# A change to a kernel

A Trainium2 kernel in raw Bass. Each change is traced through the code before it is run; then its result is given, and at the end why.

## The inputs

The reference program's inputs, by name, type and shape:

~~~text
L0_attn_x: float32 [8, 512, 256]
L0_attn_Wq: float32 [256, 256]
L0_attn_bq: float32 [256]
L0_attn_Wk: float32 [256, 256]
L0_attn_bk: float32 [256]
L0_attn_Wv: float32 [256, 256]
L0_attn_bv: float32 [256]
L0_attn_Wo: float32 [256, 256]
L0_attn_bo: float32 [256]
L0_ffn_w_gate: float32 [704, 256]
L0_ffn_w_up: float32 [704, 256]
L0_ffn_w_down: float32 [256, 704]
L1_attn_W_qkvz: float32 [256, 4096]
L1_attn_W_ba: float32 [256, 16]
L1_attn_conv_w: float32 [3072, 1, 4]
L1_attn_dt_bias: float32 [8]
L1_attn_A_log: float32 [8]
L1_attn_norm_weight: float32 [128]
L1_attn_W_out: float32 [1024, 256]
L1_ffn_fast_b: float32 [16, 16]
L1_ffn_w_fc: float32 [1024, 256]
L1_ffn_w_proj: float32 [256, 1024]
L1_ffn_u: float32 [1024, 16]
L1_ffn_v: float32 [16, 256]
L1_ffn_gate: float32 []
~~~

## The kernel

This version passes the check below. Parts that the changes do not touch are left out, as marked.

~~~python
from contextlib import ExitStack
import concourse.bass as bass
from concourse import mybir
from concourse.bass import ds
F32 = mybir.dt.float32
F32R = mybir.dt.float32r
I32 = mybir.dt.int32
BF16 = mybir.dt.bfloat16
ACT = mybir.ActivationFunctionType
ALU = mybir.AluOpType
AX = mybir.AxisListType
P = 128
B, N, D = 8, 512, 256
TPS = N // P
NT = B * TPS
DC = D // P
# ... lines 17 to 29 left out
    def sem(self, name):
        handle = self.nc.alloc_semaphore(name=f"{self.name}_{name}")
        self.sems.append(handle)
        return handle
# ... lines 34 to 48 left out
def attention(nc, sems, x, X, C, prep, ffn, Wq, bq, Wk, bk, Wv, bv, Wo, bo):
    H = 16
    DK = D // H
# ... lines 52 to 57 left out
    W = TPS * P
# ... lines 59 to 66 left out
    I = ffn[0].shape[0]
# ... lines 68 to 71 left out
    with ExitStack() as ctx:
        st = Stage(nc, ctx, sems, "at")
        sb, bank, sem = st.sb, st.bank, st.sem
# ... lines 75 to 82 left out
        xT = sb("xT", [P, DC, W])
# ... lines 84 to 106 left out
        (pq_mm, pk_mm, xt_mm, v_mm, wo_mm, nt_mm, s_mm, sta_mm, stb_mm, pv_mm) = (
            sem(n) for n in ("pq_mm", "pk_mm", "xt_mm", "v_mm", "wo_mm", "nt_mm", "s_mm", "sta_mm", "stb_mm", "pv_mm"))
        (qs_done, ks_done, xt_act, xt_dve, v_done, max_done, q2_done, add_done, expa_done, expb_done, sel_pool, pm_pool, ob_done, ri_done, ot_done) = (
            sem(n) for n in ("qs_done", "ks_done", "xt_act", "xt_dve", "v_done", "max_done", "q2_done", "add_done", "expa_done", "expb_done", "sel_pool",
                             "pm_pool", "ob_done", "ri_done", "ot_done"))
# ... lines 112 to 114 left out
        xb_done, y_done, st_done, mv_done, eps_done, rstd_done, ln_done = (
# ... lines 116 to 118 left out
        def has(u):
            return 0 <= u < UNITS
        def seq(b):
            return 0 <= b < B
# ... lines 123 to 125 left out
        first, last = -4 * TPS, (UNITS + 3) * TPS
# ... lines 127 to 132 left out
        with nc.Block() as block:
# ... lines 134 to 304 left out
            def _(dve):
# ... lines 306 to 310 left out
                def weight_step(n):
# ... lines 312 to 318 left out
                    def spread(ap):
                        return ap.unsqueeze(2).broadcast_to([rows, nb, FBLK])
# ... lines 321 to 324 left out
                    if j == 0:
                        ins = nc.vector.tensor_reduce(amax_, by_block(x_), AX.X, ALU.max, apply_absolute_value=True)
                    if j == 1:
                        ins = nc.vector.tensor_scalar(sc_, amax_, 1.0 / 6.0, 1e-12, ALU.mult, ALU.max)
                    if j == 2:
                        ins = nc.vector.reciprocal(rs_, sc_)
                    if j == 3:
                        ins = nc.vector.tensor_scalar(rs2_, rs_, 1.0 - 2.0 ** -23, None, ALU.mult)
                    if j == 4:
                        ins = nc.vector.tensor_tensor(by_block(v_), by_block(x_), spread(rs2_), ALU.mult)
                    if j == 5:
                        ins = nc.vector.tensor_scalar(e_.bitcast(I32), v_.bitcast(I32), 0x7F800000, None, ALU.bitwise_and)
                    if j == 6:
                        ins = nc.vector.tensor_scalar(e_, e_, 1.0, None, ALU.max)
                    if j == 7:
                        ins = nc.vector.scalar_tensor_tensor(g_, e_, 1.5 * 2.0 ** 22, v_, ALU.mult, ALU.add)
                    if j == 8:
                        ins = nc.vector.scalar_tensor_tensor(x_, e_, -1.5 * 2.0 ** 22, g_, ALU.mult, ALU.add)
                    if j == 9:
                        ins = nc.vector.tensor_tensor(by_block(x_), by_block(x_), spread(sc_), ALU.mult)
# ... lines 345 to 564 left out
def fp4_ffn(nc, sems, X, C, prep, w_gate, w_up, w_down):
    I = w_gate.shape[0]
# ... lines 567 to 580 left out
    with ExitStack() as ctx:
        st = Stage(nc, ctx, sems, "ff")
        sb, bank, sem = st.sb, st.bank, st.sem
# ... lines 584 to 607 left out
        yc_done, y_done, st_done, mv_done, eps_done, rstd_done, nb_done, ln_done = (
# ... lines 609 to 816 left out
def ternary_weights(prep, hidden):
    M, half = hidden // P, hidden // P * D
# ... lines 819 to 821 left out
def delta_rule(nc, sems, X, C, prep, ffn, W_qkvz, W_ba, conv_w, dt_bias, A_log, norm_weight, W_out):
    H, DK, CK = 8, P, 64
    CPT = P // CK
    NCH = N // CK
    CONVK = conv_w.shape[2]
    LEVELS = 6
    W = TPS * P
    HP = H // 2
    EPS = 1e-6
    G_, EG_, KF_, BETA_ = range(4)
    with ExitStack() as ctx:
        st = Stage(nc, ctx, sems, "gd")
        sb, bank, sem = st.sb, st.bank, st.sem
        ident = C["ident"]
        E2 = range(2)
# ... lines 837 to 845 left out
        maskc, identc = sb("maskc", [P, CK]), sb("identc", [P, CK])
# ... lines 847 to 849 left out
        mL = [sb(f"mL{l}", [P, TPS, CK], I32) for l in range(LEVELS - 1)]
        xT = sb("xT", [P, DC, W])
# ... lines 852 to 866 left out
        wh = sb("wh", [P, DC, 2, 4 * DK])
# ... lines 868 to 879 left out
            xTp = [xT, pre.sb("xT", [P, DC, W])]
# ... lines 881 to 1040 left out
        PQ = [[sb(f"PQ{e}{i}", [P, TPS, CPT, 2, CK]) for i in range(2)] for e in E2]
        kT, vT = [sb(f"kT{e}", [P, W]) for e in E2], [sb(f"vT{e}", [P, W]) for e in E2]
        zz = [sb(f"zz{i}", [P, 2, TPS, DK]) for i in range(2)]
        KK = [[sb(f"KK{e}{i}", [P, TPS, DK]) for i in range(2)] for e in E2]
        AT = [[sb(f"AT{e}{i}", [P, TPS, CK]) for i in range(2)] for e in E2]
        KE, VV = [sb(f"KE{e}", [P, TPS, DK]) for e in E2], [sb(f"VV{e}", [P, TPS, DK]) for e in E2]
        NTm, U, L, ZS = ([sb(f"{n}{e}", [P, TPS, CK]) for e in E2] for n in ("NT", "U", "L", "ZS"))
        V2, O = [sb(f"V2{e}", [P, 2, CPT, DK]) for e in E2], [sb(f"O{e}", [P, TPS, DK]) for e in E2]
        S = [sb(f"S{e}", [P, DK]) for e in E2]
# ... lines 1050 to 1052 left out
        hT = sb("hT", [P, H, W])
        y = sb("y", [P, TPS, D])
        stats, mv, rstd = sb("stats", [P, TPS, 6]), sb("mv", [P, TPS, 2]), sb("rstd", [P, TPS])
        A_, B_, F0, F1 = ([bk[e][i] for e in E2] for i in range(4))
        K_, Q_, V_, Z_ = 1, 0, 2, 3
        def per_head(*names):
            return [[sem(f"{n}{e}") for e in E2] for n in names]
        (kp_mm, zp_mm, qp_mm, vp_mm, k0_done, q0_done, v0_done, k_link, q_link, v_link, k_conv, q_conv, v_conv) = per_head(
            "kp_mm", "zp_mm", "qp_mm", "vp_mm", "k0_done", "q0_done", "v0_done", "k_link", "q_link", "v_link", "k_conv", "q_conv", "v_conv")
        k_silu, q_silu, v_silu, z_silu, k_diag, q_diag, ssk_done, ssq_done, gk_mm, gq_mm, qq_mm = per_head(
            "k_silu", "q_silu", "v_silu", "z_silu", "k_diag", "q_diag", "ssk_done", "ssq_done", "gk_mm", "gq_mm", "qq_mm")
        kt_mm, vt_mm, kk_done, vv_done, zw_done, gbl_done, gbm_done, e_done, nt_done, at_done, ui_done, idz_mm = per_head(
# ... lines 1065 to 1077 stand in the diff
        PAIRS = B * HP
        RS = NCH - 1
        gates4 = gates.rearrange("(b t h) n -> b h t n", b=B, h=H)
        def ge(eng, s, n):
            if n > 0:
                eng.wait_ge(s, n)
        def has(q):
            return 0 <= q < PAIRS
        def seq(q):
            return q // HP
        def head(q, e):
            return q % HP * 2 + e
        def column(f, q, e, t):
            return tab[:, f, seq(q) * TPS + t, head(q, e):head(q, e) + 1]
        def spread(f, q, e):
            return tab[:, f, seq(q) * TPS:(seq(q) + 1) * TPS, head(q, e)].unsqueeze(2).broadcast_to([P, TPS, DK])
# ... lines 1094 to 1099 left out
        def tiles(b_):
            return b_[:, :].rearrange("p (t n) -> p t n", t=TPS)
        def chunks(b_, half=0):
            return b_[:, half * TPS * CK:(half + 1) * TPS * CK].rearrange("p (t n) -> p t n", t=TPS)
        def rows(c):
            return slice(c * CK, (c + 1) * CK)
        def ends_seq(q):
            return has(q) and q % HP == HP - 1
        with nc.Block() as block:
            @block.sync
            def _(sp):
                def gates_in(f):
                    for e in E2:
                        ge(sp, at_done[e], f - 1)
                        src = gates4[seq(f), head(f, e), :, :]
                        for c in range(CPT):
                            sp.dma_start(gb[e][f % 2][rows(c), :, :], src[:, rows(c)].partition_broadcast(CK)).then_inc(gb_in[e][f % 2], 16)
# ... lines 1117 to 1131 left out
            def _(pool):
# ... lines 1133 to 1200 left out
                def row_scales(b):
# ... lines 1202 to 1204 left out
                    nc.gpsimd.tensor_tensor(rstd[:, :], rstd[:, :], mhalf[:, 0:TPS], ALU.pow).then_inc(rstd_done, 1)
# ... lines 1206 to 1224 left out
            def _(act):
                def first_tap(out, bank_, j, f, e, done):
                    nc.scalar.activation(out[:, :], bank_[:, :], ACT.Copy, scale=cw[:, j, head(f, e), CONVK - 1:CONVK]).then_inc(done, 1)
# ... lines 1228 to 1231 left out
                def values_first(f, e):
                    act.wait_ge(vp_mm[e], f + 1)
                    act.wait_ge(k_silu[e], f + 1)
                    first_tap(YK[e], F0[e], V_, f, e, v0_done[e])
                def queries_first(f, e):
                    act.wait_ge(qp_mm[e], f + 1)
                    ge(act, q_silu[e], f)
                    first_tap(YQ[e], F1[e], Q_, f, e, q0_done[e])
                def gate_out(f, i):
                    act.wait_ge(zp_mm[i], f + 1)
                    for e in E2:
                        ge(act, h_done[e], f - 1)
                    nc.scalar.activation(zz[f % 2][:, :, 2 * i:2 * i + 2, :].rearrange("p e t n -> p t e n"),
                                         F1[i][:, :].rearrange("p (t e n) -> p t e n", t=2, e=2), ACT.Silu).then_inc(z_silu[i], 1)
                def keys_out(f, e):
                    act.wait_ge(k_conv[e], f + 1)
# ... lines 1248 to 1253 stand in the diff
                    nc.scalar.activation(q_view(PQ[e][f % 2]), YQ[e][:, :].rearrange("p (t n) -> p t n", t=TPS), ACT.Silu).then_inc(q_silu[e], 1)
                def values_out(f, e):
                    act.wait_ge(v_conv[e], f + 1)
                    ge(act, vt_mm[e], f)
# ... lines 1258 to 1261 left out
                def heads_out(q, e):
                    act.wait_ge(ht_mm[e], q + 1)
                    ge(act, op_mm, seq(q) * TPS)
                    nc.scalar.copy(hT[:, head(q, e), :], B_[e][:, :]).then_inc(ht_out[e], 1)
                def squares(q, e, t):
                    act.wait_ge(o_done[e], q * TPS + t + 1)
                    ge(act, fac_done, q)
                    nc.scalar.activation(OS[e][:, :], O[e][:, t, :], ACT.Square, accum_out=ms[:, e, t:t + 1]).then_inc(ms_done[e], 1)
                def front(f, n):
# ... lines 1271 to 1273 left out
                    if n == 1:
                        keys_out(f, 0)
                    if n == 2:
                        gate_out(f, 0)
# ... lines 1278 to 1283 stand in the diff
                            decays(f + 1, 0)
                            decays(f + 1, 1)
                    if n == 7:
                        values_first(f, 1)
                    if n == 8:
                        queries_first(f, 0)
                act.wait_ge(xt_mm, 1)
                nc.scalar.copy(xT[:, 0, :], B_[0][:, :]).then_inc(xt_act, 1)
                decays(0, 0)
                decays(0, 1)
                for q in range(-1, PAIRS):
                    f = q + 1
                    for n in range(NCH + 1):
                        for e in E2:
                            m = n
                            if has(q) and 1 <= m < NCH:
                                c, t = m % CPT, m // CPT
                                act.wait_ge(p1_mm[e], q * RS + m)
                                ge(act, ht_mm[e], q)
                                nc.scalar.copy(O[e][rows(c), t, :], A_[e][rows(1 - c), 0:DK]).then_inc(o1_done[e], 1)
# ... lines 1304 to 1311 left out
                    for l in range(1, LEVELS):
                        for e in E2:
                            if has(f):
                                act.wait_ge(z_mm[e], f * (LEVELS - 1) + l)
                                nc.scalar.copy(ZS[e][:, :, :], chunks(A_[e])).then_inc(zs_done[e], 1)
                        if l == 1 and has(f):
                            queries_first(f, 1)
# ... lines 1319 to 1330 stand in the diff
                            nc.scalar.copy(xT[:, 0, :], B_[0][:, :]).then_inc(xt_act, 1)
                    if has(f):
# ... lines 1333 to 1340 stand in the diff
                    if s == 1:
                        dve.wait_ge(first, f + 1)
                    else:
                        dve.wait_ge(link, f * (CONVK - 2) + s - 1)
                    nc.vector.scalar_tensor_tensor(out[:, s:W], bank_[:, 0:W - s], cw[:, j, head(f, e), CONVK - 1 - s:CONVK - s], out[:, s:W],
                                                   ALU.mult, ALU.add).then_inc(link if s < CONVK - 1 else done, 1)
                def keys_tap(f, e, s):
                    tap(YK[e], F0[e], K_, f, e, s, k0_done[e], k_link[e], k_conv[e])
                def queries_tap(f, e, s):
# ... lines 1350 to 1359 stand in the diff
                    nc.vector.tensor_tensor(DG[e][:, :, :], bank_, wide(identc), ALU.mult).then_inc(diag, 1)
                    dve.wait_ge(diag, n)
                    nc.vector.tensor_reduce(ss[:, e, :], DG[e][:, :, :], AX.X, ALU.add).then_inc(done, 1)
                def key_norms(f, e):
                    dve.wait_ge(gk_mm[e], f + 1)
                    ge(dve, rk_done, f)
                    ge(dve, ssq_done[e], f)
                    squares(chunks(F1[e]), ssk, e, k_diag[e], f + 1, ssk_done[e])
                def query_norms(f, e):
# ... lines 1369 to 1371 left out
                    squares(chunks(F1[e], 1), ssq, e, q_diag[e], f + 1, ssq_done[e])
                def lower(f, e):
# ... lines 1374 to 1376 left out
                    ge(dve, z_mm[e], f * (LEVELS - 1))
                    for t in range(TPS):
                        last = nc.vector.scalar_tensor_tensor(NTm[e][:, t, :], F1[e][:, t * CK:(t + 1) * CK], cneg[f % 2][:, e, t:t + 1],
                                                              gb[e][f % 2][:, t, :], ALU.mult, ALU.mult)
                    last.then_inc(nt_done[e], 1)
                def first_level(f, e):
                    dve.wait_ge(nt_done[e], f + 1)
# ... lines 1384 to 1390 stand in the diff
                    if l < LEVELS - 1:
                        last = nc.vector.copy_predicated(side(L[e], l, 0), side(mL[l], l, 0), bank_side(A_[e], 0, l, 0))
                    last.then_inc(u_done[e], 1)
                def attention_rows(f, e):
                    dve.wait_ge(gq_mm[e], f + 1)
                    nc.vector.tensor_tensor(AT[e][f % 2][:, :, :], chunks(F1[e]), gb[e][f % 2][:, :, :], ALU.mult).then_inc(at_done[e], 1)
                def values_scaled(f, e):
                    dve.wait_ge(vt_mm[e], f + 1)
                    dve.wait_ge(rk_done, f + 1)
                    nc.vector.tensor_tensor(VV[e][:, :, :], tiles(F0[e]), cols(rkinv[:, e, :]), ALU.mult).then_inc(vv_done[e], 1)
                def new_values(f, e):
                    dve.wait_ge(vk_mm[e], f + 1)
                    nc.vector.tensor_tensor(VV[e][:, :, :], tiles(F0[e]), cols(cc[:, e, :]), ALU.mult).then_inc(vnc_done[e], 1)
                def heads_scaled(q, e):
                    dve.wait_ge(fac_done, q + 1)
                    dve.wait_ge(o_done[e], (q + 1) * TPS)
# ... lines 1407 to 1410 left out
                    last.then_inc(h_done[e], 1)
                def residual(b, t):
                    dve.wait_ge(op_mm, b * TPS + (t // 2 + 1) * 2)
                    ge(dve, ln_done, b * TPS)
                    nc.vector.tensor_tensor(y[:, t, :], B_[t // 2][:, t % 2 * D:(t % 2 + 1) * D], X[:, b * TPS + t, :], ALU.add).then_inc(y_done, 1)
                def statistics(b):
                    for t in range(TPS):
                        dve.wait_ge(y_done, b * TPS + t + 1)
                        nc.vector.bn_stats(stats[:, t, :], y[:, t, :]).then_inc(st_done, 1)
                    for t in range(TPS):
                        dve.wait_ge(st_done, b * TPS + t + 1)
                        nc.vector.bn_aggr(mv[:, t, :], stats[:, t, :]).then_inc(mv_done, 1)
                def normalize(b):
                    dve.wait_ge(rstd_done, b + 1)
                    for t in range(TPS):
                        nc.vector.tensor_scalar(X[:, b * TPS + t, :], y[:, t, :], mv[:, t, 0:1], rstd[:, t:t + 1],
                                                ALU.subtract, ALU.mult).then_inc(ln_done, 1)
                M = w_fc.shape[0] // P
                HIDDEN = w_fc.shape[0]
                RND = 1.5 * 2.0 ** 23
                PIECE = 512 // D
                FSTEPS, PSTEPS = 2 + 4 * (M // PIECE), 2 + 7 * DC
                FIRST_TERN = 5
                def ternary_step(n):
# ... lines 1435 to 1438 left out
                    if n < FSTEPS:
                        part, j = rawf, n
                        pieces, scale, rscale, cols = M // PIECE, scf, rsf, D
                    else:
                        part, j = rawp, n - FSTEPS
                        pieces, scale, rscale, cols = DC, scp, rsp, HIDDEN
                    w = part.shape[1] // pieces
                    if j < pieces:
                        ins = nc.vector.tensor_reduce(scale[:, j * w:(j + 1) * w], part[:, j * w:(j + 1) * w, :], AX.X, ALU.add,
                                                      apply_absolute_value=True)
                    elif j == pieces:
                        ins = nc.vector.tensor_scalar(scale, scale, 1.0 / cols, 1e-5, ALU.mult, ALU.max)
                    elif j == pieces + 1:
                        ins = nc.vector.reciprocal(rscale, scale)
                    elif part is rawf:
                        i, step = divmod(j - pieces - 2, 3)
                        x_ = part[:, i * w:(i + 1) * w, :]
                        if step == 0:
                            ins = nc.vector.tensor_tensor(x_, x_, rscale[:, i * w:(i + 1) * w].unsqueeze(2).broadcast_to([P, w, cols]), ALU.mult)
                        elif step == 1:
                            ins = nc.vector.tensor_scalar(x_, x_, -1.0, 1.0, ALU.max, ALU.min)
                        else:
                            ins = nc.vector.tensor_scalar(x_, x_, RND, -RND, ALU.add, ALU.add)
                    else:
                        i, step = divmod(j - pieces - 2, 6)
                        half, step = divmod(step, 3)
                        x_ = part[:, i:i + 1, half * cols // 2:(half + 1) * cols // 2]
                        if step == 0:
                            ins = nc.vector.tensor_tensor(x_, x_, rscale[:, i:i + 1].unsqueeze(2).broadcast_to([P, 1, cols // 2]), ALU.mult)
                        elif step == 1:
                            ins = nc.vector.tensor_scalar(x_, x_, -1.0, 1.0, ALU.max, ALU.min)
                        else:
                            ins = nc.vector.tensor_scalar(x_, x_, RND, -RND, ALU.add, ALU.add)
                    ins.then_inc(tern_step, 1)
                def front_early(f, n):
                    if n == 1:
                        keys_tap(f, 0, 3)
# ... lines 1476 to 1493 stand in the diff
                        keys_tap(f, 0, 2)
                    if n == 1:
# ... lines 1496 to 1510 stand in the diff
                dve.wait_ge(xt_mm, DC)
# ... lines 1512 to 1522 stand in the diff
                                c, t = m % CPT, m // CPT
                                dve.wait_ge(p1_mm[e], q * RS + m)
                                if m == 1:
                                    dve.wait_ge(vnc_done[e], q + 1)
                                nc.vector.scalar_tensor_tensor(V2[e][rows(c), t % 2, c, :], A_[e][rows(c), 0:DK], cneg[q % 2][rows(c), e, t:t + 1],
                                                               VV[e][rows(c), t, :], ALU.mult, ALU.add).then_inc(w_done[e], 1)
                        if has(f):
                            front_early(f, n)
                        for e in E2:
                            m = n
                            if has(q) and 0 <= m < NCH:
                                dve.wait_ge(ds_mm[e], q * NCH + m + 1)
                                if m == 0:
                                    ge(dve, p1_mm[e], q * RS)
                                    nc.vector.tensor_copy(S[e][:, :], A_[e][:, DK:2 * DK]).then_inc(s_done[e], 1)
                                else:
                                    col = ((seq(q) * TPS + m // CPT) * H + head(q, e)) * CPT + m % CPT
                                    dve.wait_ge(s_done[e], q * NCH + m)
                                    if q == 0 and m == 1:
# ... lines 1542 to 1549 stand in the diff
                                t = m // CPT
                                dve.wait_ge(oi_mm[e], q * TPS + t + 1)
                                dve.wait_ge(o1_done[e], q * RS + m)
                                if t == 0:
                                    dve.wait_ge(oz_done[e], q + 1)
                                nc.vector.scalar_tensor_tensor(O[e][:, t, :], O[e][:, t, :], column(EG_, q, e, t), B_[e][:, 0:DK],
# ... lines 1556 to 1576 stand in the diff
                            values_scaled(f, 0)
                            values_scaled(f, 1)
                        for e in E2:
                            if has(f):
# ... lines 1581 to 1585 left out
                    if ends_seq(f) and has(f + 1):
                        dve.wait_ge(xt_mm, DC * (seq(f) + 2))
                        nc.vector.tensor_copy(xT[:, 1, :], B_[1][:, :]).then_inc(xt_dve, 1)
# ... lines 1589 to 1601 left out
            def _(pe):
                def x_in(b, c):
                    for t in range(TPS):
                        last = nc.tensor.transpose(B_[c][:, t * P:(t + 1) * P], X[:, b * TPS + t, c * P:(c + 1) * P], ident[:, :])
                    last.then_inc(xt_mm, 1)
                def project(out, e, col, k, done):
                    ins = nc.tensor.matmul(out[:, :], wh[:, k, e, col * DK:(col + 1) * DK], xT[:, k, :], start=k == 0, stop=k == DC - 1)
                    if k == DC - 1:
                        ins.then_inc(done, 1)
                def keys_in(f, e, k):
                    if k == 0:
                        pe.wait_ge(w_in, 16 * (f + 1))
                        pe.wait_ge(xt_act, seq(f) + 1)
                        pe.wait_ge(xt_dve, seq(f) + 1)
                        ge(pe, vnc_done[e], f)
                    project(F0[e], e, 1, k, kp_mm[e])
                def gate_in(f, t):
                    i = t // 2
                    ge(pe, kc_done[i], f)
                    for k in range(DC):
                        last = nc.tensor.matmul(F1[i][:, t % 2 * 2 * DK:(t % 2 + 1) * 2 * DK].rearrange("p (e n) -> p e n", e=2),
# ... lines 1623 to 1635 stand in the diff
                        last = nc.tensor.transpose(F0[e][:, t * P:(t + 1) * P], kT[e][:, t * P:(t + 1) * P], ident[:, :])
                    last.then_inc(kt_mm[e], 1)
                def values_across(f, e):
                    pe.wait_ge(v_silu[e], f + 1)
                    for t in range(TPS):
                        last = nc.tensor.transpose(F0[e][:, t * P:(t + 1) * P], vT[e][:, t * P:(t + 1) * P], ident[:, :])
                    last.then_inc(vt_mm[e], 1)
                def key_gram(f, e):
                    pe.wait_ge(k_silu[e], f + 1)
                    pe.wait_ge(z_silu[e], f + 1)
                    for t in range(TPS):
                        for c in range(CPT):
                            k_c = kT[e][:, t * P + c * CK:t * P + (c + 1) * CK]
                            last = nc.tensor.matmul(F1[e][rows(c), t * CK:(t + 1) * CK], k_c, k_c, start=True, stop=True)
                    last.then_inc(gk_mm[e], 1)
                def query_gram(f, e):
                    pe.wait_ge(q_silu[e], f + 1)
                    for t in range(TPS):
                        for c in range(CPT):
                            q_c = q_tile(PQ[e][f % 2], t)[:, rows(c)]
                            last = nc.tensor.matmul(F1[e][rows(c), (TPS + t) * CK:(TPS + t + 1) * CK], q_c, q_c, start=True, stop=True)
                    last.then_inc(qq_mm[e], 1)
                    for t in range(TPS):
                        for c in range(CPT):
                            last = nc.tensor.matmul(F1[e][rows(c), t * CK:(t + 1) * CK], kT[e][:, t * P + c * CK:t * P + (c + 1) * CK],
                                                    q_tile(PQ[e][f % 2], t)[:, rows(c)], start=True, stop=True)
                    last.then_inc(gq_mm[e], 1)
                def lower_across(f, e):
# ... lines 1664 to 1670 stand in the diff
                    pe.wait_ge(h_done[e], q + 1)
                    for t in range(TPS):
                        last = nc.tensor.transpose(B_[e][:, t * P:(t + 1) * P], O[e][:, t, :], ident[:, :])
                    last.then_inc(ht_mm[e], 1)
                def project_out(b, t):
                    if b == 0 and t == 0:
                        pe.wait_ge(wout_in, 16)
                    if t == 0:
                        for e in E2:
                            pe.wait_ge(ht_out[e], (b + 1) * HP)
                    for h in range(H):
                        last = nc.tensor.matmul(B_[t // 2][:, t % 2 * D:(t % 2 + 1) * D], hT[:, h, t * P:(t + 1) * P], wout[:, h, :],
                                                start=h == 0, stop=h == H - 1)
                    last.then_inc(op_mm, 1)
                def front_early(f, n):
# ... lines 1686 to 1692 left out
                    if n == 3:
                        gate_in(f, 3)
                    if n == 4:
                        key_gram(f, 1)
# ... lines 1697 to 1707 stand in the diff
                        keys_in(f, 1, 1)
                    if n == 1:
                        gate_in(f, 1)
                    if n == 2:
                        keys_across(f, 0)
                    if n == 3:
                        key_gram(f, 0)
                        keys_across(f, 1)
                    if n == 4:
                        values_in(f, 0, 0)
# ... lines 1718 to 1724 stand in the diff
                    f = q + 1
                    for n in range(NCH + 1):
                        for e in E2:
                            m = n
                            if has(q) and 1 <= m < NCH:
                                pe.wait_ge(s_done[e], q * NCH + m)
                                nc.tensor.matmul(A_[e][:, 0:DK], PQ[e][q % 2][:, m // CPT, m % CPT, :, :].rearrange("p s n -> p (s n)"), S[e][:, :],
                                                 start=True, stop=True).then_inc(p1_mm[e], 1)
                        if has(f):
                            front_early(f, n)
                        for e in E2:
                            m = n
# ... lines 1737 to 1752 stand in the diff
                                t = m // CPT
                                if t == 0:
                                    pe.wait_ge(at_done[e], q + 1)
                                    if ends_seq(q - 1):
                                        pe.wait_ge(y_done, (seq(q - 1) + 1) * TPS)
# ... lines 1758 to 1765 stand in the diff
                            front_late(f, n)
                    for l in range(1, LEVELS):
                        for e in E2:
                            if has(f):
                                pe.wait_ge(u_done[e], f * LEVELS + l)
                                if l == 1:
                                    ge(pe, s_done[e], f * NCH)
                                for t in range(TPS):
                                    for c in range(CPT):
# ... lines 1775 to 1784 stand in the diff
                        if l == 5 and ends_seq(q):
                            project_out(seq(q), 0)
                        for e in E2:
                            if has(f):
                                pe.wait_ge(zs_done[e], f * (LEVELS - 1) + l)
                                for t in range(TPS):
                                    for c in range(CPT):
                                        last = nc.tensor.matmul(A_[e][rows(c), (TPS + t) * CK:(TPS + t + 1) * CK], ZS[e][rows(c), t, :],
                                                                U[e][rows(c), t, :], start=True, stop=True)
                                if l < LEVELS - 1:
                                    for t in range(TPS):
                                        for c in range(CPT):
# ... lines 1797 to 1804 stand in the diff
                    if ends_seq(f) and has(f + 1):
                        for e in E2:
                            ge(pe, ht_out[e], q + 1)
                        x_in(seq(f) + 1, 0)
                        x_in(seq(f) + 1, 1)
                    if has(f):
                        query_gram(f, 0)
                        query_gram(f, 1)
                        for e in E2:
                            pe.wait_ge(u_done[e], f * LEVELS + LEVELS)
                            pe.wait_ge(vv_done[e], f + 1)
                            for t in range(TPS):
                                for c in range(CPT):
                                    last = nc.tensor.matmul(F0[e][rows(c), t * P:(t + 1) * P], U[e][rows(c), t, :], VV[e][rows(c), t, :],
# ... lines 1819 to 1828 left out
def ternary_ffn(nc, sems, X, C, prep, out, fast_b, w_fc, w_proj, u, v, gate):
    HID = w_fc.shape[0]
    R = fast_b.shape[0]
    M = HID // P
    RND = 1.5 * 2.0 ** 23
    S4 = 4 * R
    W = TPS * P
# ... lines 1836 to 1839 left out
    with ExitStack() as ctx:
        st = Stage(nc, ctx, sems, "tf")
        sb, bank, sem = st.sb, st.bank, st.sem
# ... lines 1843 to 1856 left out
        xT = sb("xT", [P, DC, W])
# ... lines 1858 to 1874 left out
        xt_mm, xt_out, xhi_done, xlo_done, t2_mm, t2_out, t2_hi, t2_done = (
            sem(n) for n in ("xt_mm", "xt_out", "xhi_done", "xlo_done", "t2_mm", "t2_out", "t2_hi", "t2_done"))
        h_mm, h_out, sq_done, qhi_done, qlo_done, y_mm, ys_done, y_done, st_done, mv_done, eps_done, rstd_done, nbp_done, nb_done, ln_done = (
# ... lines 1878 to 1883 left out
        first, last = -M, SLOTS + M
        def seq(b):
            return 0 <= b < B
# ... lines 1887 to 1889 left out
        with nc.Block() as block:
# ... lines 1891 to 1923 left out
            def _(act):
# ... lines 1925 to 1938 left out
                for s in range(first, last):
# ... lines 1940 to 1957 left out
                    if m == TAIL_N and seq(b - 1):
                        act.wait_ge(nb_done, b)
                        for t in range(TPS):
                            nc.scalar.activation(X[:, (b - 1) * TPS + t, :], y[(b - 1) % 2][:, t, :], ACT.Identity, bias=nb[:, t:t + 1],
                                                 scale=rstd[:, t:t + 1]).then_inc(ln_done, 1)
# ... lines 1963 to 2093 left out
def build(nc, a, out, stages="ABCD"):
    sems = []
    with ExitStack() as ctx:
        X = ctx.enter_context(nc.sbuf_tensor("X", [P, NT, D], F32))
# ... lines 2098 to 2135 left out
~~~

## The check

Each version is built for the chip and then run in the instruction-level simulator with its race detector on. The run must end, and the outputs must be finite and agree with the reference within bounds. A version can fail by a data race, a semaphore race, a deadlock, NaN or inf, wrong values, a read of memory that it has not written, or a refusal by the build. The simulator fills memory that was never written with NaN and refuses most reads of bytes that still belong to an earlier tile.

## Change 1, to the kernel above

~~~diff
--- before.py
+++ after.py
@@ -1065,13 +1065,13 @@
             "kt_mm", "vt_mm", "kk_done", "vv_done", "zw_done", "gbl_done", "gbm_done", "e_done", "nt_done", "at_done", "ui_done", "idz_mm")
         z_mm, zs_done, y_mm, u_done, vk_mm, kc_mm, vnc_done, kc_done, oz_done = per_head(
             "z_mm", "zs_done", "y_mm", "u_done", "vk_mm", "kc_mm", "vnc_done", "kc_done", "oz_done")
-        p1_mm, w_done, o1_done, ds_mm, s_done, oi_mm, o_done, ms_done, h_done, ht_mm, ht_out = per_head(
-            "p1_mm", "w_done", "o1_done", "ds_mm", "s_done", "oi_mm", "o_done", "ms_done", "h_done", "ht_mm", "ht_out")
+        ks_done, p1_mm, w_done, o1_done, ds_mm, s_done, oi_mm, o_done, ms_done, h_done, ht_mm, ht_out = per_head(
+            "ks_done", "p1_mm", "w_done", "o1_done", "ds_mm", "s_done", "oi_mm", "o_done", "ms_done", "h_done", "ht_mm", "ht_out")
         gb_in = [[sem(f"gb_in{e}{i}") for i in range(2)] for e in E2]
         rk_step, rk_done, rq_step, rq_done, fac_step, fac_done = (
             sem(n) for n in ("rk_step", "rk_done", "rq_step", "rq_done", "fac_step", "fac_done"))
-        xt_mm, xt_act, xt_dve, op_mm, y_done, st_done, mv_done, eps_done, rstd_done, ln_done, v2_clear = (
-            sem(n) for n in ("xt_mm", "xt_act", "xt_dve", "op_mm", "y_done", "st_done", "mv_done", "eps_done", "rstd_done", "ln_done", "v2_clear"))
+        xt_mm, xt_act, xt_dve, op_mm, y_done, st_done, mv_done, eps_done, rstd_done, ln_done = (
+            sem(n) for n in ("xt_mm", "xt_act", "xt_dve", "op_mm", "y_done", "st_done", "mv_done", "eps_done", "rstd_done", "ln_done"))
         w_fc, w_proj = ffn
         rawf, rawp, scf, scp, rsf, rsp = ternary_weights(prep, w_fc.shape[0])
         raw_in, tern_step = sem("raw_in"), sem("tern_step")
@@ -1248,6 +1248,11 @@
                     ge(act, gq_mm[e], f)
                     ge(act, kt_mm[e], f)
                     nc.scalar.activation(kT[e][:, :], YK[e][:, :], ACT.Silu).then_inc(k_silu[e], 1)
+                def keys_to_state(f, e):
+                    act.wait_ge(kt_mm[e], f + 1)
+                    for t in range(TPS):
+                        last = nc.scalar.activation(KK[e][f % 2][:, t, :], F0[e][:, t * P:(t + 1) * P], ACT.Copy, scale=column(KF_, f, e, t))
+                    last.then_inc(ks_done[e], 1)
                 def queries_out(f, e):
                     act.wait_ge(q_conv[e], f + 1)
                     ge(act, p1_mm[e], (f - 1) * RS)
@@ -1278,6 +1283,9 @@
                     if n == 3:
                         keys_out(f, 1)
                         gate_out(f, 1)
+                        keys_to_state(f, 0)
+                    if n == 4:
+                        keys_to_state(f, 1)
                     if n == 5:
                         values_first(f, 0)
                         if has(f + 1):
@@ -1319,12 +1327,11 @@
                             values_out(f, 0)
                         if l == 2 and has(f):
                             values_out(f, 1)
-                        if l == 3 and has(f):
-                            queries_out(f, 0)
                         if l == 4 and has(q):
                             heads_out(q, 0)
                             heads_out(q, 1)
                         if l == 5 and has(f):
+                            queries_out(f, 0)
                             queries_out(f, 1)
                         if l == 5 and ends_seq(f) and has(f + 1):
                             act.wait_ge(xt_mm, DC * (seq(f) + 1) + 1)
@@ -1333,8 +1340,10 @@
                         for e in E2:
                             act.wait_ge(kc_mm[e], f + 1)
                             for c in range(CPT):
-                                last = nc.scalar.copy(PQ[e][f % 2][:, :, c, c, :], chunks((A_[e], F1[e])[c]))
-                            last.then_inc(kc_done[e], 1)
+                                nc.scalar.copy(PQ[e][f % 2][:, :, c, c, :], chunks((A_[e], F1[e])[c]))
+                        for e in E2:
+                            act.wait_ge(vnc_done[e], f + 1)
+                            nc.scalar.copy(V2[e][rows(0), 0, 0, :], VV[e][rows(0), 0, :]).then_inc(kc_done[e], 1)
             @block.vector
             def _(dve):
                 def tap(out, bank_, j, f, e, s, first, link, done):
@@ -1350,10 +1359,8 @@
                     tap(YQ[e], F1[e], Q_, f, e, s, q0_done[e], q_link[e], q_conv[e])
                 def values_tap(f, e, s):
                     tap(YK[e], F0[e], V_, f, e, s, v0_done[e], v_link[e], v_conv[e])
-                def keys_to_state(f, e):
+                def keys_to_inverse(f, e):
                     dve.wait_ge(kt_mm[e], f + 1)
-                    nc.vector.tensor_tensor(KK[e][f % 2][:, :, :], tiles(F0[e]), spread(KF_, f, e), ALU.mult)
-                def keys_to_inverse(f, e):
                     ge(dve, kc_mm[e], f)
                     nc.vector.tensor_tensor(KE[e][:, :, :], tiles(F0[e]), spread(EG_, f, e), ALU.mult).then_inc(kk_done[e], 1)
                 def squares(bank_, ss, e, diag, n, done):
@@ -1384,7 +1391,7 @@
                     dve.wait_ge(ui_done[e], f + 1)
                     nc.vector.copy_predicated(U[e][:, :, :], mU[0][:, :, :], NTm[e][:, :, :])
                     dve.wait_ge(idz_mm[e], f + 1)
-                    nc.vector.copy_predicated(L[e][:, :, :], mL[0][:, :, :], chunks(F1[e])).then_inc(u_done[e], 1)
+                    nc.vector.copy_predicated(L[e][:, :, :], mL[0][:, :, :], chunks(B_[e], 1)).then_inc(u_done[e], 1)
                 def level(f, e, l):
                     dve.wait_ge(y_mm[e], f * (LEVELS - 1) + l)
                     last = nc.vector.copy_predicated(side(U[e], l, 1), side(mU[l], l, 1), bank_side(A_[e], 1, l, 1))
@@ -1476,18 +1483,11 @@
                     if n == 2:
                         keys_tap(f, 1, 2)
                     if n == 3:
-                        keys_to_state(f, 0)
+                        keys_to_inverse(f, 0)
                     if n == 4:
                         key_norms(f, 0)
-                    if n == 5:
-                        keys_to_inverse(f, 1)
                     if n == 6:
                         lower(f, 1)
-                    if n == 7:
-                        first_level(f, 0)
-                def front_middle(f, n):
-                    if n == 7:
-                        first_level(f, 1)
                 def front_late(f, n):
                     if n == 0:
                         keys_tap(f, 0, 1)
@@ -1496,15 +1496,16 @@
                         keys_tap(f, 1, 1)
                     if n == 2:
                         keys_tap(f, 1, 3)
-                    if n == 3:
-                        keys_to_inverse(f, 0)
                     if n == 4:
                         key_norms(f, 1)
-                        keys_to_state(f, 1)
+                        keys_to_inverse(f, 1)
                     if n == 5:
                         lower(f, 0)
                     if n == 6:
                         values_tap(f, 0, 1)
+                    if n == 7:
+                        first_level(f, 0)
+                        first_level(f, 1)
                     if n == 8:
                         values_tap(f, 0, 2)
                         values_tap(f, 0, 3)
@@ -1512,11 +1513,12 @@
                 nc.vector.tensor_copy(xT[:, 1, :], B_[1][:, :]).then_inc(xt_dve, 1)
                 for e in E2:
                     for c in range(CPT):
-                        last = nc.vector.memset(V2[e][rows(1 - c), :, c, :], 0.0)
-                last.then_inc(v2_clear, 1)
+                        nc.vector.memset(V2[e][rows(1 - c), :, c, :], 0.0)
                 for q in range(-1, PAIRS):
                     f = q + 1
                     for n in range(NCH + 1):
+                        if n == 0 and ends_seq(q - 1):
+                            statistics(seq(q - 1))
                         for e in E2:
                             m = n
                             if has(q) and 1 <= m < NCH:
@@ -1542,8 +1544,6 @@
                                         dve.wait_ge(egl_in, 16)
                                     nc.vector.scalar_tensor_tensor(S[e][:, :], S[e][:, :], egl_row[:, col:col + 1], A_[e][:, DK:2 * DK],
                                                                    ALU.mult, ALU.add).then_inc(s_done[e], 1)
-                        if has(f):
-                            front_middle(f, n)
                         for e in E2:
                             m = n
                             if has(q) and 0 <= m < NCH and m % CPT == CPT - 1:
@@ -1556,21 +1556,21 @@
                                                                ALU.mult, ALU.add).then_inc(o_done[e], 1)
                         if has(f):
                             front_late(f, n)
-                        if n == 4 and ends_seq(q - 1):
-                            statistics(seq(q - 1))
-                        if n == 8 and ends_seq(q - 1):
-                            normalize(seq(q - 1))
+                        if n == 0 and ends_seq(q - 2):
+                            normalize(seq(q - 2))
                     for l in range(1, LEVELS):
                         if l == 1 and has(f):
-                            for s in range(1, CONVK):
-                                values_tap(f, 1, s)
+                            values_tap(f, 1, 1)
+                            values_tap(f, 1, 2)
                         if l == 2 and has(f):
-                            for s in range(1, CONVK):
-                                queries_tap(f, 0, s)
+                            values_tap(f, 1, 3)
+                            queries_tap(f, 0, 1)
+                            queries_tap(f, 0, 2)
                         if l == 3 and has(q):
                             heads_scaled(q, 0)
                             heads_scaled(q, 1)
                         if l == 4 and has(f):
+                            queries_tap(f, 0, 3)
                             for s in range(1, CONVK):
                                 queries_tap(f, 1, s)
                         if l == 5 and has(f):
@@ -1623,13 +1623,18 @@
                                                 xT[:, k, t * P:(t + 1) * P], wh[:, k, :, 3 * DK:4 * DK], start=k == 0, stop=k == DC - 1)
                     if t % 2 == 1:
                         last.then_inc(zp_mm[i], 1)
-                def queries_in(f, e):
-                    pe.wait_ge(u_done[e], f * LEVELS + 1)
-                    for k in range(DC):
-                        project(F1[e], e, 0, k, qp_mm[e])
+                def queries_in(f, e, k):
+                    pe.wait_ge(nt_done[e], f + 1)
+                    project(F1[e], e, 0, k, qp_mm[e])
                 def values_in(f, e, k):
                     pe.wait_ge(kk_done[e], f + 1)
+                    pe.wait_ge(ks_done[e], f + 1)
                     project(F0[e], e, 2, k, vp_mm[e])
+                def values_half(f, e, half):
+                    cut = slice(half * W // 2, (half + 1) * W // 2)
+                    ins = nc.tensor.matmul(F0[e][:, cut], wh[:, DC - 1, e, 2 * DK:3 * DK], xT[:, DC - 1, cut], start=False, stop=True)
+                    if half == 1:
+                        ins.then_inc(vp_mm[e], 1)
                 def keys_across(f, e):
                     pe.wait_ge(k_silu[e], f + 1)
                     for t in range(TPS):
@@ -1664,7 +1669,7 @@
                     pe.wait_ge(nt_done[e], f + 1)
                     for t in range(TPS):
                         for c in range(CPT):
-                            last = nc.tensor.matmul(F1[e][rows(c), t * CK:(t + 1) * CK], NTm[e][rows(c), t, :], identc[rows(c), :],
+                            last = nc.tensor.matmul(B_[e][rows(c), (TPS + t) * CK:(TPS + t + 1) * CK], NTm[e][rows(c), t, :], identc[rows(c), :],
                                                     start=True, stop=True)
                     last.then_inc(idz_mm[e], 1)
                 def heads_across(q, e):
@@ -1697,11 +1702,9 @@
                     if n == 5:
                         values_in(f, 0, 1)
                     if n == 6:
-                        values_in(f, 1, 1)
+                        values_half(f, 1, 0)
                     if n == 7:
-                        lower_across(f, 1)
-                    if n == 8:
-                        queries_in(f, 0)
+                        queries_in(f, 0, 0)
                 def front_late(f, n):
                     if n == 0:
                         keys_in(f, 1, 0)
@@ -1718,7 +1721,14 @@
                     if n == 5:
                         values_in(f, 1, 0)
                     if n == 6:
+                        values_half(f, 1, 1)
+                    if n == 7:
                         lower_across(f, 0)
+                        lower_across(f, 1)
+                    if n == 8:
+                        queries_in(f, 0, 1)
+                        queries_in(f, 1, 0)
+                        queries_in(f, 1, 1)
                 x_in(0, 0)
                 x_in(0, 1)
                 for q in range(-1, PAIRS):
@@ -1737,16 +1747,11 @@
                             if has(q) and 0 <= m < NCH:
                                 c, t = m % CPT, m // CPT
                                 if m == 0:
-                                    pe.wait_ge(vnc_done[e], q + 1)
                                     pe.wait_ge(kc_done[e], q + 1)
-                                    fixed, moving = KK[e][q % 2][rows(c), t, :], VV[e][rows(c), t, :]
                                 else:
                                     pe.wait_ge(w_done[e], q * RS + m)
                                     pe.wait_ge(o1_done[e], q * RS + m)
-                                    if q == 0 and m == 1:
-                                        pe.wait_ge(v2_clear, 1)
-                                    fixed, moving = KK[e][q % 2][:, t, :], V2[e][:, t % 2, c, :]
-                                nc.tensor.matmul(A_[e][:, DK:2 * DK], fixed, moving, start=True, stop=True).then_inc(ds_mm[e], 1)
+                                nc.tensor.matmul(A_[e][:, DK:2 * DK], KK[e][q % 2][:, t, :], V2[e][:, t % 2, c, :], start=True, stop=True).then_inc(ds_mm[e], 1)
                         for e in E2:
                             m = n
                             if has(q) and 0 <= m < NCH and m % CPT == CPT - 1:
@@ -1758,8 +1763,7 @@
                                 else:
                                     pe.wait_ge(o_done[e], q * TPS + t)
                                 for c in range(CPT):
-                                    moving = VV[e][rows(c), t, :] if t == 0 and c == 0 else V2[e][rows(c), t % 2, c, :]
-                                    last = nc.tensor.matmul(B_[e][rows(c), 0:DK], AT[e][q % 2][rows(c), t, :], moving,
+                                    last = nc.tensor.matmul(B_[e][rows(c), 0:DK], AT[e][q % 2][rows(c), t, :], V2[e][rows(c), t % 2, c, :],
                                                             start=True, stop=True)
                                 last.then_inc(oi_mm[e], 1)
                         if has(f):
@@ -1775,10 +1779,9 @@
                                         last = nc.tensor.matmul(A_[e][rows(c), t * CK:(t + 1) * CK], NTm[e][rows(c), t, :], L[e][rows(c), t, :],
                                                                 start=True, stop=True)
                                 last.then_inc(z_mm[e], 1)
-                        if l == 1 and has(f):
-                            queries_in(f, 1)
                         if l == 3 and has(f):
                             values_across(f, 0)
+                            values_across(f, 1)
                         if l == 4 and has(q):
                             heads_across(q, 0)
                             heads_across(q, 1)
@@ -1797,8 +1800,6 @@
                                             last = nc.tensor.matmul(A_[e][rows(c), t * CK:(t + 1) * CK], U[e][rows(c), t, :], ZS[e][rows(c), t, :],
                                                                     start=True, stop=True)
                                 last.then_inc(y_mm[e], 1)
-                        if l == 3 and has(f):
-                            values_across(f, 1)
                         if l == 5 and ends_seq(q):
                             for t in range(1, TPS):
                                 project_out(seq(q), t)
~~~

### Trace

1. Hunks in order.
- Semaphores: `ks_done` added per head, `v2_clear` removed.
- ACT: new `keys_to_state` reads F0 and writes KK. It is called at n=3 and n=4.
- ACT: `queries_out(f, 0)` moves to l=5. The PQ copies lose their increment. A copy of VV into `V2[rows(0),0,0]` after `vnc_done` now carries `kc_done`.
- DVE: `keys_to_inverse` waits `kt_mm` itself, at n=3 early (head 0) and n=4 late (head 1).
- DVE: `first_level` reads `chunks(B_[e], 1)` in place of F1, at n=7 late.
- DVE: V2 memsets carry no increment. `statistics` and `normalize` move. Value and query taps are spread over l.
- PE: `queries_in` is split by k behind `nt_done`. `values_in` also waits `ks_done`. `values_half` splits the k=1 product.
- PE: `lower_across` writes B_ columns 256 to 511, both heads at n=7 late.
- PE: ds and oi use V2 throughout. `values_across(f, 1)` moves to l=3.

2. V2. Does ds at m=0 read zeros in rows 64 to 127 of `V2[:,0,0,:]`? The memset with c=0 writes rows(1) there. PE waits only `kc_done[e] >= q+1`. ACT increments it after `act.wait_ge(vnc_done[e], f + 1)`, and DVE increments `vnc_done` long after the memsets on a strict FIFO queue. The memset chain is ordered.
Overwriting: for f=q+1 the ACT copy follows `vnc_done`, so it follows the `vk_mm` that PE issues behind pair q's ds m=4 and oi t=2. This closes.

3. `kc_done` losing its place on the PQ copies. ACT issues both PQ copies for each head before its V2 copies, and p1 at m=1 sits behind ds m=0 through `s_done`. `gate_in` waits `kc_done[i] >= f`, so the F1 reads are over. KK is also covered, since `keys_to_state` precedes the V2 copy on ACT.

4. `values_half`. `values_in(f, 1, 0)` at n=5 starts the whole F0[1] bank. The halves at n=6 (early, columns 0 to 255; late, 256 to 511) use `start=False, stop=True`, with the increment on half 1. The sums are complete when `vp_mm[1]` rises.

5. Deadlock. ACT at n=3 waits `kt_mm[0]`, produced by PE at n=2 late from `k_silu[0]` (ACT n=1). ACT at n=4 waits `kt_mm[1]`, from PE n=3 late after `keys_out(f, 1)`. PE at n=4 late waits `ks_done[0]` and `kk_done[0]`, both due from n=3. `values_across(f, 1)` at l=3 needs `values_out(f, 1)` (ACT l=2), which needs `values_tap(f, 1, 3)` (DVE l=2). None of these needs PE's l=3. `queries_out(f, 0)` at l=5 needs DVE's l=4 tap. No cycle appears in the printed lines.

6. Statistics. At HP=4 a pair q=4 runs `statistics(0)` at n=0, and q=5 runs `normalize(0)`. The next residual of that buffer comes after q=7. The placement of `row_scales` on Pool and the tail for the last sequence are left out.

7. F0. Are the two readers of the transposed keys ordered? Before, DVE ran both. Now ACT runs `nc.scalar.activation(KK[e][f % 2][:, t, :], F0[e][:, t * P:(t + 1) * P], ...)` after `kt_mm[e] >= f+1`. DVE runs `nc.vector.tensor_tensor(KE[e][:, :, :], tiles(F0[e]), ...)` after the same `kt_mm[e]` and `kc_mm[e] >= f`. For f=0, head 0, both are at n=3 and released by the same increment. Nothing makes DVE wait on `ks_done` or ACT on `kk_done`; only PE waits on both.
All 128 partitions of one bank are then read by two engines at once. The Trainium skill's PSUM page counts ScalarE-read against VectorE-read on one bank and quadrant as a collision, and this pair is unordered. A byte-only detector would let two reads pass, so a pair with a write is the firmer test.

8. B_. `lower_across` now writes `B_[e][rows(c), (TPS + t) * CK:...]`, with c=0,1 covering all partitions and columns 256 to 511. In the same trip oi uses columns 0 to 127 of that bank. Take q=0, f=1, n=7. PE issues oi for t=3 into B_[0] and raises `oi_mm[0]` to 4, does the same for B_[1], then enters `front_late` and `lower_across(f, 0)`.
Its only wait is `pe.wait_ge(nt_done[e], f + 1)`. That count comes from `lower(f, 0)` at DVE n=5 late and `lower(f, 1)` at n=6 early, both earlier than DVE's n=7 work.
DVE at n=7 first runs both S updates behind `ds_mm`, then reads `B_[e][:, 0:DK]` into O after `oi_mm`.

9. Does some wait make PE hold until that read ends? The oi wait `pe.wait_ge(o_done[e], q * TPS + t)` at t=3 asks for 3, the t=2 read; the t=3 read raises it to 4. Nothing before `lower_across` asks for 4. So PE may write B_[0] while DVE reads B_[0], one bank and the same four quadrants, with columns disjoint.
The skill says disjoint columns of one bank still collide. In the passing code `lower_across` went to F1, which the oi read does not touch. Elsewhere this kernel respects whole banks: ds waits both `w_done` and `o1_done` before writing another part of A_, and the residual waits for both halves, `(t // 2 + 1) * 2`.

10. Remaining B_ uses. `first_level` reads B_ after `idz_mm`. The next PE write of B_ there is `heads_across`, which waits `h_done`, issued by DVE after `first_level`. The x transposes follow the level loop. These close.

11. Weighing. Ordering of V2, KK and the split projections holds, and no hang or missing initial write was found. Two unordered PSUM bank accesses remain: ACT and DVE reading F0, reachable from the prologue pair on, and PE writing B_ at n=7 while DVE still reads the t=3 output, from q=0 on. Values would stay right in a byte model, so the forecast is a race report on a PSUM bank, with the B_ write against the read as the firmer case.

Verdict before the run: it fails with a data race (chance of passing: 13 in 100).

### Result

The version failed with a data race.

~~~text
PsumBankConflict: PSUM bank conflict (core 0): Activation READ(gd_bk02) and the earlier DVE READ(gd_bk02) both use PSUM bank 2, partitions 0-31, and nothing orders them: the earlier instruction is DVE instruction #1203 and engine Activation is only synchronized with DVE instructions through #1202.
Prior Instruction I-18852 : DVE TensorTensor wait:S[gd_kt_mm0]>=1 out=[dt.float32@gd_KE0_set:[[512, 128], [1, 512]]] in=[dt.float32@gd_bk02_set:[[512, 128], [1, 512]], dt.float32@gd_tab_set+256:[[1024, 128], [8, 4], [0, 128]]] op=AluOpType.mult  update:S[gd_kk_done0]++1
Current Instruction I-13670 : ACT Activation wait:S[gd_kt_mm0]>=1 out=[dt.float32@gd_KK00_set:[[512, 128], [1, 128]]] in=[dt.float32@gd_bk02_set:[[512, 128], [1, 128]], 0, dt.float32@gd_tab_set+512:[[1024, 128], [1, 1]], 0] func=ActivationFunctionType.Copy 
~~~

## Trying a fix

Step 7 found it: `gd_bk02` is F0[0], the DVE read raising `gd_kk_done0` is `keys_to_inverse`, the Activation read is `keys_to_state`. ACT must wait for `kk_done`. Steps 8 and 9 name the same slip in `lower_across`, which must wait for `o_done`.

~~~diff
--- before.py
+++ after.py
@@ -1251,4 +1251,5 @@
                 def keys_to_state(f, e):
                     act.wait_ge(kt_mm[e], f + 1)
+                    act.wait_ge(kk_done[e], f + 1)
                     for t in range(TPS):
                         last = nc.scalar.activation(KK[e][f % 2][:, t, :], F0[e][:, t * P:(t + 1) * P], ACT.Copy, scale=column(KF_, f, e, t))
@@ -1668,4 +1669,5 @@
                 def lower_across(f, e):
                     pe.wait_ge(nt_done[e], f + 1)
+                    ge(pe, o_done[e], f * TPS)
                     for t in range(TPS):
                         for c in range(CPT):
~~~

The ACT read of each F0 bank now follows the DVE read, and `lower_across` follows the fourth read of pair q, since f * TPS is (q + 1) * TPS. DVE reaches `kk_done[1]` at n=4 and the O read at n=7 without needing the waiting instruction, so no cycle shows in the printed lines. The left-out ACT and Pool lines, the half-bank product and the moved statistics remain the risk; a pass is likelier than not. Chance of passing: 77 in 100.

The patched version stopped with an error in the simulator.

~~~text
RuntimeError: I-27367: start=False matmul into gd_bk12 outside an open accumulation group in that PSUM bank (none started, already stopped, or the data belongs to another group): missing start=True?
~~~

### A second try, on top of the first

The run no longer reports the first fault, and another that it hid now shows: a matmul in `gd_bk12`, which by the `bk[e][i]` order is F0[1], finds no open accumulation group. `values_in(f, 1, 0)` at n=5 opens one over all W columns with `start=k == 0` and leaves it open. At n=6 `values_half(f, 1, 0)` carries `stop=True`, which ends the group of the bank. `values_half(f, 1, 1)`, still `start=False`, then adds to a group already stopped. The line that set it off is the matmul of `values_half`, whose `stop=True` ignores `half`. The group has to stay open until the second half, so `stop` must depend on `half`. Setting `start=True` instead would drop the k=0 product. No other printed product is split by columns.

~~~diff
--- before.py
+++ after.py
@@ -1634,5 +1634,5 @@
                 def values_half(f, e, half):
                     cut = slice(half * W // 2, (half + 1) * W // 2)
-                    ins = nc.tensor.matmul(F0[e][:, cut], wh[:, DC - 1, e, 2 * DK:3 * DK], xT[:, DC - 1, cut], start=False, stop=True)
+                    ins = nc.tensor.matmul(F0[e][:, cut], wh[:, DC - 1, e, 2 * DK:3 * DK], xT[:, DC - 1, cut], start=False, stop=half == 1)
                     if half == 1:
                         ins.then_inc(vp_mm[e], 1)
~~~

One group in F0[1] now opens at n=5, takes both halves at n=6 and closes with the second, the one that raises `vp_mm[1]`; nothing else writes that bank in between. The risk is a check that wants the first 256 columns stopped by a matmul of their own, which the message's wording by bank speaks against. Later pairs, the `o_done` wait and the moved `normalize` are not yet shown to run clean. Chance of passing: 77 in 100.

The patched version passed the check.

The run confirms that the three edits together pass; none was tested alone, so the `o_done` wait is not proven, and the patched version was not run on a chip. The patch cures the fault and keeps the change, giving up the overlap of the two F0 reads and of `lower_across` with the last O read. DVE waiting for `ks_done` is another place. `gate_in` also fills F1 in column halves, but as separate products, each with its own `start=k == 0`, so the stop of the first half does not harm the second.

## Why change 1 failed

The deciding rule is the first message's: two engines on one PSUM bank and partition group need an order, reads against reads included. The Trainium skill's PSUM page says the same per bank and quadrant. In the passing kernel before the change both readers were DVE instructions on one queue, and moving `keys_to_state` to ACT removed that.

The second message gives another rule, that of the simulator's check on open groups: a `start=False` matmul under that check needs a group still open in its bank, so of products that share one group on the same partitions only the last may stop it. Before the change `project` kept this with `stop=k == DC - 1` over the whole width.

A chip would be harmed too by the first fault if the reads overlap. The page measured ScalarE-read against VectorE-read raising `PSUM_COLLISION` with mostly wrong data. For the second, it measured that setting `last_mm` has no observable effect on the accumulation. By that measurement the third edit, which only changes a `stop` flag, leaves the sums on a chip as they were: it answers the simulator's check on open groups, while the `kk_done` wait removes a fault that a chip could meet.

The trace in hindsight. Step 7 decided the first fault, naming the pair, the shared `kt_mm` and f=0.

Step 4 quoted `start=False, stop=True` for both halves and did not ask whether the first stop closes the group. Step 11's claim that the ordering of the split projections "holds" passed over the fault that the second run showed.

False: step 7's "a pair with a write is the firmer test" and step 11's "firmer case". The check reported read against read, reachable at q=-1, whereas the `oi` read needs q=0.

Step 5 holds: `values_out(f, 1)` and `values_tap(f, 1, 3)` stand at l=2 on ACT and DVE, before either engine's l=3.

False: step 1, "`values_across(f, 1)` moves to l=3". It stood at l=3 already, after the `zs_done` products, and only moves ahead of them.

False: step 8, "first runs both S updates". At m=7 the V2 updates come earlier.

False for q=-1: step 10, "The next PE write of B_ there is `heads_across`". That call needs `has(q)`, so after the prologue the next write is the `oi` product of pair 0.

The first result settles the read-read doubt. The B_ conflict of steps 8 and 9 follows from the printed waits, but no run reported it: the patched version orders it with `o_done` and was not run without that wait. Step 6 leaned on left-out lines.

To carry over. When one of two readers of a PSUM bank moves to another engine, check that one read is ordered after the other, for instance by a wait on a semaphore that the other's read increments. A shared wait on the producer orders neither, and two reads conflict by bank and quadrant. When a product is split by columns into pieces of one accumulation group, let only the last piece carry the stop.
